# A change to a kernel

A Trainium2 kernel in Tile. Each change is traced through the code before it is run; then its result is given, and at the end why.

## The inputs

From the reference program:

~~~python
kernel_name = 'mk_xattn_seq_d1_seqx_r2_d3dc25'
_drawn_inputs = setup_inputs
def setup_inputs(seed: int=0):
    np.random.seed(seed)
    _w = jnp.asarray
    def _rec_inputs():
        import jax
        import jax.numpy as jnp
        _rk = jax.random.key(seed)
        x = -0.0003929 + 0.9999 * jax.random.normal(jax.random.fold_in(_rk, 1), (8, 512, 1024), jnp.float32)
        _lenS = 512 - jax.random.randint(jax.random.fold_in(_rk, 7), (8,), 0, max(1, 512 // 4) + 1, jnp.int32)
        _lenS2 = 512 - jax.random.randint(jax.random.fold_in(_rk, 8), (8,), 0, max(1, 512 // 4) + 1, jnp.int32)
        _ctx_2048P = jax.random.normal(jax.random.fold_in(_rk, 11), (8, 16, 1024), jnp.float32)
        _ctx_2048c = jax.random.dirichlet(jax.random.fold_in(_rk, 511), 0.3 * jnp.ones((16,), jnp.float32), (8, 512))
        _ctx_2048t = jnp.einsum('bsk,bkd->bsd', _ctx_2048c, _ctx_2048P)
        _ctx_2048t = _ctx_2048t * jax.lax.rsqrt(jnp.mean(jnp.square(_ctx_2048t)) + 1e-12) * 0.953939
        ctx_2048 = 2.81802e-05 + 1.00001 * (_ctx_2048t + 0.3 * jax.random.normal(jax.random.fold_in(_rk, 611), (8, 512, 1024), jnp.float32))
        return (x, ctx_2048)
    x, ctx_2048 = _rec_inputs()
    def _L0_xattn_setup():
        import jax, jax.numpy as jnp
        import numpy as np
        B, C1, C2, N = (8, 512, 512, 1024)
        D = C2 // 8
        key = jax.random.key(seed)
        ks = jax.random.split(key, 8)
        s1 = 1.0 / np.sqrt(C1)
        s2 = 1.0 / np.sqrt(C2)
        return {'x1': jax.random.normal(ks[0], (B, C1, N), jnp.float32), 'x2': jax.random.normal(ks[1], (B, C2, N), jnp.float32), 'Wq': jax.random.uniform(ks[2], (D, C1), jnp.float32, -s1, s1), 'bq': jax.random.uniform(ks[3], (D,), jnp.float32, -s1, s1), 'Wk': jax.random.uniform(ks[4], (D, C2), jnp.float32, -s2, s2), 'bk': jax.random.uniform(ks[5], (D,), jnp.float32, -s2, s2), 'Wv': jax.random.uniform(ks[6], (C1, C2), jnp.float32, -s2, s2), 'bv': jax.random.uniform(ks[7], (C1,), jnp.float32, -s2, s2)}
    _L0_xattn_all = _L0_xattn_setup()
    _L0_xattn_in = {k: v for k, v in _L0_xattn_all.items() if k in ('Wq', 'bq', 'Wk', 'bk', 'Wv', 'bv')}
    del _L0_xattn_all
    return {'x': x, 'ctx_2048': ctx_2048, 'L0_xattn_Wq': _L0_xattn_in['Wq'], 'L0_xattn_bq': _L0_xattn_in['bq'], 'L0_xattn_Wk': _L0_xattn_in['Wk'], 'L0_xattn_bk': _L0_xattn_in['bk'], 'L0_xattn_Wv': _L0_xattn_in['Wv'], 'L0_xattn_bv': _L0_xattn_in['bv']}
def setup_inputs(seed=0):
    import zlib
    import numpy as np
    out = dict(_drawn_inputs(seed))
    spreads = {}
    factors = {'L0_xattn_bq': 2.746, 'L0_xattn_bk': 8.0}
    for name, (base, spread) in spreads.items():
        noise = np.random.default_rng([zlib.crc32(name.encode()), seed]).standard_normal(out[name].shape)
        drawn = base * np.exp(spread * noise) if base else spread * noise
        out[name] = jnp.asarray(drawn.astype(out[name].dtype))
    for name, factor in factors.items():
        out[name] = (out[name] * factor).astype(out[name].dtype)
    return out
~~~

## The kernel

This version passes the check below.

~~~python
from contextlib import ExitStack
import concourse.bass as bass
import concourse.tile as tile
from concourse import mybir
from concourse.bass import ts
from concourse.bass_isa import ReduceOp
from concourse._compat import with_exitstack
F32 = mybir.dt.float32
FR = mybir.dt.float32r
AF = mybir.ActivationFunctionType
ALU = mybir.AluOpType
AX = mybir.AxisListType
T = 4096.0
SPLIT = 1.0 - 2.0**-13
@with_exitstack
def kernel_body(
    ctx: ExitStack,
    tc: tile.TileContext,
    x1: bass.AP,
    x1T: bass.AP,
    x2: bass.AP,
    wqk: bass.AP,
    bqk: bass.AP,
    wvT: bass.AP,
    bv: bass.AP,
    outT: bass.AP,
):
    nc = tc.nc
    P = 128
    B, C, N = x1.shape
    D = wqk.shape[3]
    CT = C // P
    MT = N // P
    H = 512
    QN = 256
    lo, hi = slice(0, D), slice(D, 2 * D)
    const = ctx.enter_context(tc.tile_pool(name="const", bufs=1))
    sb = ctx.enter_context(tc.tile_pool(name="sb", bufs=1))
    dram = ctx.enter_context(tc.tile_pool(name="dram", bufs=2, space=bass.MemoryType.DRAM))
    ps_a = ctx.enter_context(tc.tile_pool(name="ps_a", bufs=3, space=bass.MemoryType.PSUM))
    ps_s = ctx.enter_context(tc.tile_pool(name="ps_s", bufs=1, space=bass.MemoryType.PSUM))
    wqk_sb = const.tile([P, 2, CT, D], F32, name="wqk_sb")
    bqk_sb = const.tile([P, 2], F32, name="bqk_sb")
    seed = const.tile([P, C], F32, name="bv_seed")
    w = {k: const.tile([P, CT, C], FR, name=f"w{k}") for k in "hld"}
    class Batch:
        def __init__(self, b):
            self.b = b
            self.x, self.c, self.v, self.raw, self.top = {}, {}, {}, {}, {}
            self.e, self.es, self.den, self.r, self.mx = {}, {}, {}, {}, {}
            self.X, self.Y, self.y, self.v4 = {}, {}, {}, {}
            self.xq = lambda h, c: self.x[h][:, c, :]
    def f32(t):
        return t.bitcast(F32)
    def load_x(s, x, *halves):
        for h in halves:
            s.x[h] = sb.tile([P, CT, H], F32, tag="x", name=f"x{s.b}_{x.tensor.name}_{h}", bufs=2)
            nc.sync.dma_start(s.x[h], x[s.b].rearrange("(t p) n -> p t n", p=P)[:, :, ts(h, H)])
    def project(s, which, x):
        ps = ps_s.tile([P, 2, H], F32, tag="sc", name=f"ps_{'qk'[which]}_{s.b}")[:, 0, :]
        for c in range(CT):
            for h, r in ((0, lo), (1, hi)):
                nc.tensor.matmul(
                    ps[r, :], wqk_sb[:, which, c, :], x(h, c), start=(c == 0), stop=(c == CT - 1)
                )
        return ps
    def queries(s):
        ps = project(s, 0, s.xq)
        s.q = sb.tile([P, N], F32, tag="q", name=f"q_{s.b}")
        for h, r in ((0, lo), (1, hi)):
            nc.scalar.activation(s.q[r, ts(h, H)], ps[r, :], AF.Identity, bias=bqk_sb[r, 0:1])
        for h, r, o in ((0, lo, hi), (1, hi, lo)):
            nc.sync.dma_start(s.q[o, ts(h, H)], s.q[r, ts(h, H)])
    def keys(s):
        ps = project(s, 1, lambda h, c: s.x[h][:, c, :])
        s.k = sb.tile([P, H], F32, tag="k", name=f"k_{s.b}")
        nc.scalar.activation(s.k, ps, AF.Identity, bias=bqk_sb[:, 1:2])
    def scores(s, Q, part):
        if part == 0:
            s.raw[Q] = sb.tile([P, MT, QN], F32, tag="raw", name=f"e_{s.b}_{Q}", bufs=3)
        ps = ps_s.tile([P, 2, H], F32, tag="sc", name=f"ps_s_{s.b}_{Q}_{part}")
        for z in range(2):
            i = 2 * part + z
            for g, r in ((0, lo), (1, hi)):
                nc.tensor.matmul(
                    ps[:, g, ts(z, QN)], s.k[r, ts(i, P)], s.q[r, ts(Q, QN)], start=True, stop=True,
                    skip_group_check=True,
                )
        to = s.raw[Q].rearrange("p (g i) n -> p g i n", g=2)[:, :, 2 * part : 2 * part + 2, :]
        nc.scalar.copy(to, ps.rearrange("p g (i n) -> p g i n", i=2))
    def highest(s, Q):
        r = s.raw[Q]
        f = sb.tile([P, 4, QN], F32, tag="fold", name=f"max_{s.b}_{Q}")
        nc.vector.tensor_tensor(f, r[:, 0:4, :], r[:, 4:8, :], ALU.max)
        nc.vector.tensor_tensor(f[:, 0:2, :], f[:, 0:2, :], f[:, 2:4, :], ALU.max)
        nc.vector.tensor_tensor(f[:, 0, :], f[:, 0, :], f[:, 1, :], ALU.max)
        s.top[Q] = sb.tile([P, QN], F32, tag="top", name=f"top_{s.b}_{Q}", bufs=2)
        nc.gpsimd.partition_all_reduce(s.top[Q], f[:, 0, :], P, ReduceOp.max)
    def unit(s, u):
        return s.raw[u // 2][:, :, ts(u % 2, P)]
    def lower(s, u):
        e = unit(s, u)
        top = s.top[u // 2][:, ts(u % 2, P)].unsqueeze(1).to_broadcast([P, MT, P])
        nc.vector.tensor_tensor(e, e, top, ALU.subtract)
    def exponential(s, u):
        e = unit(s, u)
        nc.scalar.activation(e, e, AF.Exp)
    def half_of(k, shape, name):
        return sb.tile(shape, FR, tag=f"k{k}", name=f"k{k}_{name}", bufs=5)
    def high(s, u):
        e = unit(s, u)
        s.e[u] = {"h": half_of("h", [P, MT, P], f"e{s.b}_{u}")}
        nc.scalar.activation(s.e[u]["h"], e, AF.Copy, scale=SPLIT)
    def rests(s, u):
        e, k = unit(s, u), s.e[u]
        k["l"] = half_of("l", [P, MT, P], f"e{s.b}_{u}")
        k["d"] = half_of("d", [P, MT, P], f"e{s.b}_{u}")
        nc.vector.tensor_tensor(k["l"], e, f32(k["h"]), ALU.subtract)
        nc.vector.scalar_tensor_tensor(k["d"], f32(k["l"]), -T, f32(k["h"]), ALU.mult, ALU.add)
    def begin_sum(s, Q):
        s.es[Q] = sb.tile([P, 4, QN], F32, tag="es", name=f"es_{s.b}_{Q}")
        nc.scalar.copy(s.es[Q], s.raw[Q][:, 0:4, :])
        nc.gpsimd.dma_start(s.es[Q], s.raw[Q][:, 4:8, :], accum_op=ALU.add)
    def total(s, Q):
        den = sb.tile([P, 4 * QN], F32, tag="den", name=f"den_{s.b}_{Q}")
        nc.gpsimd.partition_all_reduce(den, s.es[Q].rearrange("p g n -> p (g n)"), P, ReduceOp.add)
        row = dram.tile([1, 4 * QN], F32, tag="row", name=f"row_{s.b}_{Q}")
        nc.gpsimd.dma_start(row, den[0:1, :])
        few = sb.tile([P, 2, 4], F32, tag="few", name=f"few_{s.b}_{Q}", bufs=2)
        with nc.allow_non_contiguous_dma(reason="one row to a column"):
            for t in range(2):
                nc.gpsimd.dma_start(few[:, t, :], row.rearrange("o (g t p) -> t p (o g)", g=4, t=2)[t])
        s.den[Q] = few
    def shares(s, Q):
        r = sb.tile([P, 3, 2], F32, tag="r", name=f"r_{s.b}_{Q}", bufs=2)
        nc.vector.tensor_reduce(r[:, 0, :], s.den[Q], axis=AX.X, op=ALU.add)
        nc.vector.reciprocal(r[:, 0, :], r[:, 0, :])
        nc.vector.tensor_scalar_mul(r[:, 1, :], r[:, 0, :], 1.0 + 1.0 / T)
        nc.vector.tensor_scalar_mul(r[:, 2, :], r[:, 0, :], 1.0 / T)
        s.r[Q] = r
    def chunk(s, k):
        src = s.x[k // 2][:, :, ts(k % 2, QN)]
        p = {z: half_of(z, [P, CT, QN], f"x{s.b}_{k}") for z in "hld"}
        nc.scalar.activation(p["h"], src, AF.Copy, scale=SPLIT)
        s.c[k] = p
        def rest():
            nc.vector.tensor_tensor(p["l"], src, f32(p["h"]), ALU.subtract)
            nc.vector.scalar_tensor_tensor(p["d"], f32(p["l"]), -T, f32(p["h"]), ALU.mult, ALU.add)
        return rest
    def seed_x(s, j):
        s.X[j] = ps_a.tile([P, C], F32, tag="X", name=f"ps_vX_{s.b}_{j}")
        nc.scalar.copy(s.X[j], seed)
    def values(s, j):
        k, cols = s.c[j // 2], ts(j % 2, P)
        s.Y[j] = ps_a.tile([P, C], F32, tag="Y", name=f"ps_vY_{s.b}_{j}")
        for z, ps in (("d", s.Y[j]), ("h", s.X[j]), ("l", s.X[j])):
            for c in range(CT):
                nc.tensor.matmul(
                    ps, k[z][:, c, cols], w[z][:, c, :], start=(z == "d" and c == 0),
                    stop=(z != "h" and c == CT - 1), skip_group_check=True,
                )
        s.y[j] = sb.tile([P, C], F32, tag="y", name=f"vy_{s.b}_{j}", bufs=2)
        nc.scalar.copy(s.y[j], s.Y[j])
    def take_values(s, j):
        if j % 2 == 0:
            s.v4[j // 2] = sb.tile([P, 2, C], F32, tag="v4", name=f"v4_{s.b}_{j // 2}")
        nc.vector.scalar_tensor_tensor(s.v4[j // 2][:, j % 2, :], s.X[j], T + 1.0, s.y[j], ALU.mult, ALU.subtract)
    def high_values(s, p):
        s.v[p] = {z: sb.tile([P, 2, C], FR, tag=f"v{z}{p}", name=f"v{z}_{s.b}_{p}") for z in "hld"}
        nc.scalar.activation(s.v[p]["h"], s.v4[p], AF.Copy, scale=SPLIT / T)
    def rest_values(s, p):
        v = s.v[p]
        nc.vector.scalar_tensor_tensor(v["l"], f32(v["h"]), -T, s.v4[p], ALU.mult, ALU.add)
        nc.vector.tensor_tensor(v["d"], f32(v["h"]), f32(v["l"]), ALU.subtract)
    def results(s, u, hook=None):
        e = s.e[u]
        X = ps_a.tile([P, C], F32, tag="X", name=f"ps_oX_{s.b}_{u}")
        Y = ps_a.tile([P, C], F32, tag="Y", name=f"ps_oY_{s.b}_{u}")
        for m in range(MT):
            v = s.v[m // 2]
            for z, ps in (("d", Y), ("h", X), ("l", X)):
                nc.tensor.matmul(
                    ps, e[z][:, m, :], v[z][:, m % 2, :], start=(m == 0 and z != "l"),
                    stop=(m == MT - 1 and z != "h"), skip_group_check=True,
                )
            if m == MT // 2 - 1 and hook:
                hook()
        s.X[u], s.Y[u] = X, Y
    def take_results(s, u):
        r = s.r[u // 2]
        y = sb.tile([P, C], F32, tag="y", name=f"oy_{s.b}_{u}", bufs=2)
        nc.scalar.activation(y, s.Y[u], AF.Identity, scale=r[:, 2, u % 2 : u % 2 + 1])
        o = sb.tile([P, C], F32, tag="o", name=f"o_{s.b}_{u}", bufs=4)
        nc.vector.scalar_tensor_tensor(o, s.X[u], r[:, 1, u % 2 : u % 2 + 1], y, ALU.mult, ALU.subtract)
        nc.gpsimd.dma_start(o, x1T[s.b, ts(u, P), :], accum_op=ALU.add)
        nc.sync.dma_start(outT[s.b, ts(u, P), :], o)
    def split_weights():
        raw = sb.tile([P, CT, C], F32, tag="raw", name="w_raw", bufs=3)
        big = sb.tile([P, CT, C], F32, tag="raw", name="w_big", bufs=3)
        nc.sync.dma_start(raw, wvT)
        yield
        for z in (slice(0, 2), slice(2, 4)):
            nc.scalar.activation(w["h"][:, z], raw[:, z], AF.Copy, scale=SPLIT)
            nc.scalar.mul(big[:, z], raw[:, z], T)
            nc.vector.scalar_tensor_tensor(w["l"][:, z], f32(w["h"][:, z]), -T, big[:, z], ALU.mult, ALU.add)
            nc.vector.tensor_tensor(w["d"][:, z], f32(w["h"][:, z]), f32(w["l"][:, z]), ALU.subtract)
    def head(s):
        nc.scalar.dma_start(wqk_sb, wqk)
        nc.gpsimd.dma_start(bqk_sb, bqk)
        nc.gpsimd.dma_start(seed, bv.broadcast_to([P, C]))
        load_x(s, x2, 0, 1)
        weights = split_weights()
        next(weights)
        x1_sb = {}
        for h in range(2):
            for z in range(2):
                x1_sb[h, z] = t = sb.tile([P, 2, H], F32, tag=f"v{'hl'[z]}{2 + h}", name=f"x1_head_{h}{z}")
                nc.sync.dma_start(
                    t, x1[s.b, 2 * z * P : 2 * (z + 1) * P, ts(h, H)].rearrange("(t p) n -> p t n", p=P)
                )
        warm = const.tile([P, C], F32, name="warm")
        nc.vector.memset(warm, 0.0)
        for i in range(3):
            ps = ps_a.tile([P, C], F32, tag="X", name=f"ps_warm{i}")
            nc.tensor.matmul(ps, warm[:, 0:P], warm, start=True, stop=True)
        nc.scalar.activation(warm[:, 0:1], warm[:, 0:1], AF.Exp)
        rest = chunk(s, 0)
        rest()
        keys(s)
        for _ in weights:
            pass
        nc.scalar.mul(seed, seed, T / (T + 1.0))
        seed_x(s, 0)
        seed_x(s, 1)
        for k in (1, 2, 3):
            chunk(s, k)()
        s.xq = lambda h, c: x1_sb[h, c // 2][:, c % 2, :]
    def first_values(s, n):
        for j in range(MT):
            values(s, j)
            if j + 2 < MT:
                seed_x(s, j + 2)
            take_values(s, j)
            if j % 2:
                high_values(s, j // 2)
            if j == 2:
                queries(s)
            if j == 3:
                scores(s, 0, 0)
                scores(s, 0, 1)
                highest(s, 0)
            if j == 4:
                lower(s, 0)
                exponential(s, 0)
                high(s, 0)
                scores(s, 1, 0)
            if j == 5:
                lower(s, 1)
                exponential(s, 1)
                high(s, 1)
                rests(s, 0)
                scores(s, 1, 1)
                begin_sum(s, 0)
                load_x(n, x1, 0, 1)
            if j == 6:
                scores(s, 2, 0)
                highest(s, 1)
                rests(s, 1)
                total(s, 0)
            if j % 2:
                rest_values(s, j // 2)
        lower(s, 2)
        exponential(s, 2)
        high(s, 2)
    def later_values(s, n):
        rests(s, 0)
        for j in range(MT):
            values(s, j)
            if j in (2, 4):
                scores(s, 1, j // 2 - 1)
            if j == 6:
                scores(s, 2, 0)
            if j + 2 < MT:
                seed_x(s, j + 2)
            if j == 0:
                rest = chunk(s, 2)
            if j == 1:
                lower(s, 1)
                exponential(s, 1)
                high(s, 1)
            take_values(s, j)
            if j % 2:
                high_values(s, j // 2)
            if j == 0:
                rest()
            if j == 2:
                rest = chunk(s, 3)
                rest()
                begin_sum(s, 0)
            if j == 3:
                rests(s, 1)
            if j == 4:
                highest(s, 1)
                if n:
                    load_x(n, x1, 0, 1)
            if j == 5:
                lower(s, 2)
                exponential(s, 2)
                high(s, 2)
                total(s, 0)
            if j % 2:
                rest_values(s, j // 2)
    def all_results(s, n):
        for u in range(MT):
            hook = {0: lambda: scores(s, 2, 1), 1: lambda: scores(s, 3, 0), 2: lambda: scores(s, 3, 1)}
            if n:
                hook |= {3: lambda: queries(n), 5: lambda: keys(n), 6: lambda: scores(n, 0, 0), 7: lambda: scores(n, 0, 1)}
            results(s, u, hook.get(u))
            if u % 2 == 1 and u < 7:
                total(s, u // 2 + 1)
            if n and u == 3:
                load_x(n, x2, 0, 1)
            if u:
                take_results(s, u - 1)
            if n and u == 7:
                seed_x(n, 0)
                seed_x(n, 1)
            if n and u in (5, 6):
                rest = chunk(n, u - 5)
            if u + 2 < MT:
                rests(s, u + 2)
            if u in (0, 2):
                highest(s, u // 2 + 2)
            if u + 3 < MT:
                lower(s, u + 3)
                exponential(s, u + 3)
                high(s, u + 3)
                if u % 2 == 0:
                    begin_sum(s, u // 2 + 1)
            if n and u in (5, 6):
                rest()
            if u % 2 == 0:
                shares(s, u // 2)
        if n:
            highest(n, 0)
            lower(n, 0)
            exponential(n, 0)
            high(n, 0)
        take_results(s, MT - 1)
    states = [Batch(b) for b in range(B)] + [None]
    with tc.manual_schedule():
        head(states[0])
        for b in range(B):
            s, n = states[b : b + 2]
            (later_values if b else first_values)(s, n)
            all_results(s, n)
_OUT = (8, 1024, 512)
def kernel(x, ctx_2048, L0_xattn_Wq, L0_xattn_bq, L0_xattn_Wk, L0_xattn_bk, L0_xattn_Wv, L0_xattn_bv):
    import numpy as _np
    import concourse.bacc as _bacc
    import concourse.tile as _tile
    from concourse.bass_utils import run_bass_kernel_spmd as _run
    laid = {
        "x1": _np.asarray(x),
        "x1T": _np.asarray(x).transpose(0, 2, 1),
        "x2": _np.asarray(ctx_2048),
        "wqk": _np.stack([_np.asarray(L0_xattn_Wq), _np.asarray(L0_xattn_Wk)]).reshape(2, 64, 4, 128).transpose(3, 0, 2, 1),
        "bqk": _np.stack([_np.asarray(L0_xattn_bq), _np.asarray(L0_xattn_bk)] * 2).reshape(2, 2, 64).transpose(0, 2, 1).reshape(128, 2),
        "wvT": _np.asarray(L0_xattn_Wv).reshape(512, 4, 128).transpose(2, 1, 0),
        "bv": _np.asarray(L0_xattn_bv).reshape(1, 512),
    }
    nc = _bacc.Bacc("TRN2", target_bir_lowering=False, num_devices=1, dynamic_dma_scratch_size=8192)
    arrays, args = {}, []
    for name, a in laid.items():
        a = _np.ascontiguousarray(a)
        arrays[f"in_{name}_dram"] = a
        args.append(nc.dram_tensor(f"in_{name}_dram", a.shape, mybir.dt.from_np(a.dtype), kind="ExternalInput").ap())
    args.append(nc.dram_tensor("out_0_dram", _OUT, F32, kind="ExternalOutput").ap())
    with _tile.TileContext(nc) as tc:
        kernel_body(tc, *args)
    r = _run(nc, [arrays], core_ids=[0])
    return r.results[0]["out_0_dram"].transpose(0, 2, 1)
~~~

## The check

Each version is built for the chip and then run in the instruction-level simulator with its race detector on. The run must end, and the outputs must be finite and agree with the reference within bounds. A version can fail by a data race, a semaphore race, a deadlock, NaN or inf, wrong values, a read of memory that it has not written, or a refusal by the build. The simulator fills memory that was never written with NaN and refuses most reads of bytes that still belong to an earlier tile. Tile gives a tile its slot at its first write; tiles of one tag take their slots in the order in which the code first writes them, while other ready work may be reordered; a deadlock over slots is found when the kernel is built.

## Change 1, to the kernel above

~~~diff
--- before.py
+++ after.py
@@ -125,11 +125,11 @@
         den = sb.tile([P, 4 * QN], F32, tag="den", name=f"den_{s.b}_{Q}")
         nc.gpsimd.partition_all_reduce(den, s.es[Q].rearrange("p g n -> p (g n)"), P, ReduceOp.add)
         row = dram.tile([1, 4 * QN], F32, tag="row", name=f"row_{s.b}_{Q}")
-        nc.gpsimd.dma_start(row, den[0:1, :])
+        nc.sync.dma_start(row, den[0:1, :])
         few = sb.tile([P, 2, 4], F32, tag="few", name=f"few_{s.b}_{Q}", bufs=2)
         with nc.allow_non_contiguous_dma(reason="one row to a column"):
             for t in range(2):
-                nc.gpsimd.dma_start(few[:, t, :], row.rearrange("o (g t p) -> t p (o g)", g=4, t=2)[t])
+                nc.sync.dma_start(few[:, t, :], row.rearrange("o (g t p) -> t p (o g)", g=4, t=2)[t])
         s.den[Q] = few
     def shares(s, Q):
         r = sb.tile([P, 3, 2], F32, tag="r", name=f"r_{s.b}_{Q}", bufs=2)
@@ -159,9 +159,9 @@
                     ps, k[z][:, c, cols], w[z][:, c, :], start=(z == "d" and c == 0),
                     stop=(z != "h" and c == CT - 1), skip_group_check=True,
                 )
+    def take_values(s, j):
         s.y[j] = sb.tile([P, C], F32, tag="y", name=f"vy_{s.b}_{j}", bufs=2)
         nc.scalar.copy(s.y[j], s.Y[j])
-    def take_values(s, j):
         if j % 2 == 0:
             s.v4[j // 2] = sb.tile([P, 2, C], F32, tag="v4", name=f"v4_{s.b}_{j // 2}")
         nc.vector.scalar_tensor_tensor(s.v4[j // 2][:, j % 2, :], s.X[j], T + 1.0, s.y[j], ALU.mult, ALU.subtract)
@@ -172,7 +172,7 @@
         v = s.v[p]
         nc.vector.scalar_tensor_tensor(v["l"], f32(v["h"]), -T, s.v4[p], ALU.mult, ALU.add)
         nc.vector.tensor_tensor(v["d"], f32(v["h"]), f32(v["l"]), ALU.subtract)
-    def results(s, u, hook=None):
+    def results(s, u, hooks=None):
         e = s.e[u]
         X = ps_a.tile([P, C], F32, tag="X", name=f"ps_oX_{s.b}_{u}")
         Y = ps_a.tile([P, C], F32, tag="Y", name=f"ps_oY_{s.b}_{u}")
@@ -183,8 +183,8 @@
                     ps, e[z][:, m, :], v[z][:, m % 2, :], start=(m == 0 and z != "l"),
                     stop=(m == MT - 1 and z != "h"), skip_group_check=True,
                 )
-            if m == MT // 2 - 1 and hook:
-                hook()
+            if hooks and m in hooks:
+                hooks[m]()
         s.X[u], s.Y[u] = X, Y
     def take_results(s, u):
         r = s.r[u // 2]
@@ -235,6 +235,9 @@
         for k in (1, 2, 3):
             chunk(s, k)()
         s.xq = lambda h, c: x1_sb[h, c // 2][:, c % 2, :]
+    def soften(s, u):
+        lower(s, u)
+        exponential(s, u)
     def first_values(s, n):
         for j in range(MT):
             values(s, j)
@@ -250,13 +253,11 @@
                 scores(s, 0, 1)
                 highest(s, 0)
             if j == 4:
-                lower(s, 0)
-                exponential(s, 0)
+                soften(s, 0)
                 high(s, 0)
                 scores(s, 1, 0)
             if j == 5:
-                lower(s, 1)
-                exponential(s, 1)
+                soften(s, 1)
                 high(s, 1)
                 rests(s, 0)
                 scores(s, 1, 1)
@@ -266,93 +267,105 @@
                 scores(s, 2, 0)
                 highest(s, 1)
                 rests(s, 1)
-                total(s, 0)
+            if j == 7:
+                soften(s, 2)
+                high(s, 2)
+                soften(s, 3)
+                begin_sum(s, 1)
+                scores(s, 2, 1)
+                highest(s, 2)
             if j % 2:
                 rest_values(s, j // 2)
-        lower(s, 2)
-        exponential(s, 2)
-        high(s, 2)
-    def later_values(s, n):
-        rests(s, 0)
+        total(s, 0)
+    def later_values(s, n, p):
         for j in range(MT):
             values(s, j)
-            if j in (2, 4):
-                scores(s, 1, j // 2 - 1)
-            if j == 6:
-                scores(s, 2, 0)
+            if j in (3, 5):
+                scores(s, 2, j // 2 - 1)
+            if j == 0:
+                take_results(p, MT - 1)
+                if n:
+                    load_x(n, x1, 0, 1)
+                soften(s, 1)
+                highest(s, 1)
+            else:
+                take_values(s, j - 1)
             if j + 2 < MT:
                 seed_x(s, j + 2)
-            if j == 0:
-                rest = chunk(s, 2)
+            if j in (3, 5, 7):
+                high_values(s, j // 2 - 1)
             if j == 1:
-                lower(s, 1)
-                exponential(s, 1)
+                high(s, 0)
+                begin_sum(s, 0)
+            if j == 2:
+                rests(s, 0)
                 high(s, 1)
-            take_values(s, j)
-            if j % 2:
-                high_values(s, j // 2)
-            if j == 0:
-                rest()
-            if j == 2:
-                rest = chunk(s, 3)
-                rest()
-                begin_sum(s, 0)
-            if j == 3:
+                soften(s, 2)
+            if j in (3, 5, 7):
+                rest_values(s, j // 2 - 1)
+            if j == 4:
                 rests(s, 1)
-            if j == 4:
-                highest(s, 1)
-                if n:
-                    load_x(n, x1, 0, 1)
-            if j == 5:
-                lower(s, 2)
-                exponential(s, 2)
+                soften(s, 3)
                 high(s, 2)
                 total(s, 0)
-            if j % 2:
-                rest_values(s, j // 2)
+            if j == 5:
+                begin_sum(s, 1)
+            if j == 6:
+                highest(s, 2)
+        take_values(s, MT - 1)
+        high_values(s, 3)
+        rest_values(s, 3)
     def all_results(s, n):
         for u in range(MT):
-            hook = {0: lambda: scores(s, 2, 1), 1: lambda: scores(s, 3, 0), 2: lambda: scores(s, 3, 1)}
+            hooks = {0: {1: lambda: scores(s, 3, 0)}, 1: {3: lambda: scores(s, 3, 1)}}.get(u, {})
             if n:
-                hook |= {3: lambda: queries(n), 5: lambda: keys(n), 6: lambda: scores(n, 0, 0), 7: lambda: scores(n, 0, 1)}
-            results(s, u, hook.get(u))
+                hooks |= {
+                    0: {5: lambda: queries(n)},
+                    4: {3: lambda: keys(n)},
+                    5: {1: lambda: scores(n, 0, 0), 5: lambda: scores(n, 0, 1)},
+                    6: {3: lambda: scores(n, 1, 0)},
+                    7: {1: lambda: scores(n, 1, 1)},
+                }.get(u, {})
+            if u + 4 < MT:
+                lower(s, u + 4)
+            results(s, u, hooks)
+            if n and u == 0:
+                load_x(n, x2, 0, 1)
             if u % 2 == 1 and u < 7:
                 total(s, u // 2 + 1)
-            if n and u == 3:
-                load_x(n, x2, 0, 1)
             if u:
                 take_results(s, u - 1)
+            if 0 < u + 3 < MT:
+                high(s, u + 3)
+            if u + 4 < MT:
+                exponential(s, u + 4)
+            if u + 2 < MT:
+                rests(s, u + 2)
+            if n and u >= 4:
+                chunk(n, u - 4)()
+            if u == 1:
+                highest(s, 3)
+            if n and u == 6:
+                highest(n, 0)
             if n and u == 7:
                 seed_x(n, 0)
                 seed_x(n, 1)
-            if n and u in (5, 6):
-                rest = chunk(n, u - 5)
-            if u + 2 < MT:
-                rests(s, u + 2)
-            if u in (0, 2):
-                highest(s, u // 2 + 2)
-            if u + 3 < MT:
-                lower(s, u + 3)
-                exponential(s, u + 3)
-                high(s, u + 3)
-                if u % 2 == 0:
-                    begin_sum(s, u // 2 + 1)
-            if n and u in (5, 6):
-                rest()
+                soften(n, 0)
+            if u in (1, 3):
+                begin_sum(s, u // 2 + 2)
             if u % 2 == 0:
                 shares(s, u // 2)
-        if n:
-            highest(n, 0)
-            lower(n, 0)
-            exponential(n, 0)
-            high(n, 0)
-        take_results(s, MT - 1)
+        if not n:
+            take_results(s, MT - 1)
     states = [Batch(b) for b in range(B)] + [None]
     with tc.manual_schedule():
         head(states[0])
         for b in range(B):
             s, n = states[b : b + 2]
-            (later_values if b else first_values)(s, n)
+            if b:
+                later_values(s, n, states[b - 1])
+            else:
+                first_values(s, n)
             all_results(s, n)
 _OUT = (8, 1024, 512)
 def kernel(x, ctx_2048, L0_xattn_Wq, L0_xattn_bq, L0_xattn_Wk, L0_xattn_bk, L0_xattn_Wv, L0_xattn_bv):
~~~

### Trace

1. Hunks in order.
 - `total`: the row store and both `few` loads move from `nc.gpsimd` to `nc.sync`; tags `row`, `few`, `den`.
 - `values`/`take_values`: the allocation of `y` and the copy out of `s.Y[j]` move into `take_values`; tags `y`, PSUM `Y`.
 - `results`: a dict of hooks keyed by `m` replaces one hook at m = 3.
 - `soften` is new: `lower` then `exponential`.
 - `first_values`: `total(s, 0)` leaves j = 6 and goes after the loop; j = 7 gains `soften`, `high(s, 2)`, `begin_sum(s, 1)`, `scores(s, 2, 1)`, `highest(s, 2)`. Tags `es`, `raw`, `sc`, `fold`, `top`, `kh`.
 - `later_values`: takes `p`, runs `take_values` one trip late, drops its chunks, moves sums and scores.
 - `all_results`: new hook positions, `queries(n)` at u = 0, four chunks at u = 4..7, moved `high`/`exponential`, the last `take_results` deferred to the next batch.
 - Driver: passes `states[b - 1]`.

2. DMA queue move. `nc.sync.dma_start(row, den[0:1, :])` writes plain F32 with no accumulate and no cast, which the Trainium skill's DMA page allows from SP. The `few` loads read `row` in DRAM; both tiles are Tile's, so the store-to-load dependency gets a semaphore. The tail of the row is short runs: 128 partitions by 4 elements, far below 65,535 descriptors per engine. No fault here.

3. `take_values` now owns `y`. In `first_values`, `values(s, j)` is followed by `take_values(s, j)` in the same trip, so `s.Y[j]` is written before it is copied. In `later_values`, `values(j)` runs before `take_values(j - 1)`, so two Y tiles are live against `bufs=3`, plus at j = 0 the Y of the previous batch's u = 7. At j = 0, `values(s, 0)` takes a Y slot while `ps_oY` of u = 7 is open: two live. `take_results(p, 7)` then closes it. PSUM `X`: at j = 0 the live tiles are oX_7, vX_0, vX_1, exactly three; `seed_x(s, 2)` comes after `take_results(p, 7)`. At j = 1, `take_values(s, 0)` precedes `seed_x(s, 3)`. The bank counts fit.

4. Half tiles `kh`, five slots. Head chunks 0..3 are tiles 1..4; `high(0)` is 5; `high(1)` at j = 5 is 6 and reuses chunk 0, last read at j = 1; `high(2)` at j = 7 is 7 and reuses chunk 1, last read at j = 3. In `all_results`, u = 2 writes `high(5)` as tile 10 over e0, read by `results(s, 0)`. Chunk 0 of n at u = 4 is tile 13 over e3, read at u = 3. These rotate properly.

5. `es` in `first_values`: is the single slot free when `begin_sum(s, 1)` writes? `s.es[Q] = sb.tile([P, 4, QN], F32, tag="es", ...)` has no `bufs`, and `sb` has `bufs=1`. The trips by hand:
 - j = 5: `begin_sum(s, 0)` writes `es_0_0` and queues an accumulating DMA on gpsimd.
 - j = 6: `highest(s, 1)`, `rests(s, 1)`; the old `total(s, 0)` is gone.
 - j = 7: `begin_sum(s, 1)`: `nc.scalar.copy(s.es[Q], ...)` is the first write of `es_0_1`.
 - after the loop: `total(s, 0)` reads `s.es[0]` with `partition_all_reduce`.
 So the first write of `es_0_1` needs the release of `es_0_0`, whose last reader is written later.

6. Does the reader have a way to run first? On gpsimd the code's order is the accumulate DMA for `es_0_1`, then `highest(s, 2)`'s reduce, then `total(s, 0)`'s reduce. The body is under `tc.manual_schedule()`, in the written order. The accumulate needs the scalar copy, the copy needs the slot, the slot needs `total(s, 0)`, and that stands behind the accumulate on the same engine. Even apart from the accumulate, `highest(s, 2)`, whose reduce also stands ahead of `total(s, 0)`'s on gpsimd, depends on raw[2] written by `scores(s, 2, 1)`'s `nc.scalar.copy`, which stands behind the blocked scalar copy. The cycle closes. In the version before, `total(s, 0)` at j = 6 preceded every `begin_sum(s, 1)`, at u = 0.

7. The same test in `later_values`: `begin_sum(s, 0)` j = 1, `total(s, 0)` j = 4, `begin_sum(s, 1)` j = 5. That order is sound. In `all_results`, `total(1)` falls at u = 1 before `begin_sum(2)` in the same trip, and `total(2)` at u = 3 before `begin_sum(3)`. Only the first batch has the inverted pair.

8. `q`, one slot: when does the next batch's `q` begin? `hooks |= {0: {5: lambda: queries(n)}, ...}.get(u, {})` calls `queries(n)` inside `results(s, 0)` after m = 5. `scores(s, 3, 1)` comes from `1: {3: ...}`, thus at u = 1, m = 3, and it reads `s.q[r, ts(3, QN)]`. `s.q = sb.tile([P, N], F32, tag="q", ...)` has one slot. `q_1`'s first write, the scalar activation of the projection, needs `q_0` released, which needs those score matmuls. They in turn need the single `sc` PSUM slot, held by the projection until that activation reads it. A second cycle, independent of the first, with n present for every batch but the last.

9. `raw` and `top`. `raw[3]` is written at u = 0, m = 1, over raw[0]; rests 0 and 1 and the sum of 0 are already written. `top_3` at u = 1 replaces `top_1`, whose `lower(2)` and `lower(3)` are done at j = 7. `k` is written by `keys(n)` at u = 4, after the last scores of s. No further cycle there.

10. Weighing. Step 5's `es` order is met first in the code and step 8's `q` order next; both are one-slot tags whose next tile is first written ahead of the old tile's last reader, and neither depends on timing. Extra slots appear nowhere in the printed lines. The forecast is a slot deadlock, expected to be found while the kernel is built, before any value is computed.

Verdict before the run: it deadlocks (chance of passing: 3 in 100).

### Result

The version deadlocked.

~~~text
DeadlockException: Deadlock detected!
Tile ps_s_0_3_0_440 (needed by I-441, InstMatmult from kernel.py::85) is waiting for a slot of tag 'sc' of pool 'ps_s' (bufs=1); all of that tag's slots are held by ps_s_0_2_1_409.
Tile es_0_1_406 (needed by I-407, InstTensorCopy from kernel.py::122) is waiting for a slot of tag 'es' of pool 'sb' (bufs=1); all of that tag's slots are held by es_0_0_337.
If the tiles on a line above must be live at the same time, raise bufs= for their tag or give some of them another tag.
  line 392, in kernel: with _tile.TileContext(nc) as tc:
~~~

## Trying a fix

Steps 5 and 6 found it: es_0_1_406 waits at I-407 for es_0_0_337; ps_s_0_3_0_440 queues behind ps_s_0_2_1_409, whose copy is stuck too. Step 8's q order needs mending. Step 7 missed v4: take_values(2) writes v4[1] before high_values(0) and rest_values(0) read v4[0]. Readers must precede reuse.

~~~diff
--- before.py
+++ after.py
@@ -272,4 +272,5 @@
                 high(s, 2)
                 soften(s, 3)
+                total(s, 0)
                 begin_sum(s, 1)
                 scores(s, 2, 1)
@@ -277,5 +278,4 @@
             if j % 2:
                 rest_values(s, j // 2)
-        total(s, 0)
     def later_values(s, n, p):
         for j in range(MT):
@@ -293,5 +293,5 @@
             if j + 2 < MT:
                 seed_x(s, j + 2)
-            if j in (3, 5, 7):
+            if j in (2, 4, 6):
                 high_values(s, j // 2 - 1)
             if j == 1:
@@ -302,5 +302,5 @@
                 high(s, 1)
                 soften(s, 2)
-            if j in (3, 5, 7):
+            if j in (2, 4, 6):
                 rest_values(s, j // 2 - 1)
             if j == 4:
@@ -318,5 +318,5 @@
     def all_results(s, n):
         for u in range(MT):
-            hooks = {0: {1: lambda: scores(s, 3, 0)}, 1: {3: lambda: scores(s, 3, 1)}}.get(u, {})
+            hooks = {0: {1: lambda: scores(s, 3, 0), 3: lambda: scores(s, 3, 1)}}.get(u, {})
             if n:
                 hooks |= {
~~~

`total(s, 0)` now reads es_0_0 before es_0_1 begins, `scores(s, 3, 1)` reads q before `queries(n)` replaces it, and each v4 pair is split before the next begins. Keeping `queries(n)` at u = 0 leaves x1 read before x2 is loaded. The five-slot halves, three raw tiles and PSUM counts still fit, and no space is added. The remaining risk is another order hidden by the build's early stop; the recount shows none. Chance of passing: 88 in 100.

The patched version passed the check.

The run confirms the five hunks together, in the simulator; the patched version was not run on a chip. The patch cures the fault: each reader of `es`, `q` and `v4` is now written before the next tile's first write. The `q` and `v4` hunks were tested by no run alone. It gives up the late place of `total(s, 0)` and one trip of delay in splitting each of the first three `v4` pairs, and moves `scores(s, 3, 1)` from u = 1 to u = 0.

## Why change 1 failed

The deciding rule is the stated one that a tile takes its slot at its first write, and tiles of one tag are first written in code order. With one slot, the old tile's last reader must not depend on that write, nor stand behind it or behind work that needs it in its engine's written order. `sb` has `bufs=1`, and the tags `es`, `q` and `v4` set none.

Before the change, `total(s, 0)` stood at j = 6, ahead of `begin_sum(s, 1)` at u = 0; `scores(s, 3, 1)` at u = 2 came before `queries(n)` at u = 3; `take_values` and both splits of a pair ended in the same odd trip.

On a chip. The build stops while the instructions are being ordered, so no program exists and nothing reaches a chip.

The trace in hindsight. Steps 5 and 6 decided the case and hold.

Step 8's `q` cycle was never reached by a run: the build had stopped at the first, and the patched version writes `scores(s, 3, 1)` before `queries(n)`.

The trace did not examine `v4`, in which the code shows a third cycle: in `later_values` at j = 3, `take_values(s, 2)` first writes the next tile before `high_values(s, 0)` and `rest_values(s, 0)` read the old one. The patched version calls those two at j = 2. No run showed this cycle alone.

To carry over. When a change moves producers or consumers of a one-slot tag in a manually ordered kernel, list for each tag the old tile's last reader and the next tile's first write, and check that the reader is written first, in the first batch and in the later ones. For a tag with n slots whose tiles are released in the order of their first writes, the old tile is the one n tiles earlier.
